# A change to a kernel

A Trainium2 kernel in raw Bass. Each change is traced through the code before it is run; then its result is given, and at the end why.

## The inputs

From the reference program:

~~~python
kernel_name = 'mk_prb_d4_jaxref_r8_d48a6e'
~~~

The reference program's inputs, by name, type and shape:

~~~text
L0_attn_x: float32 [4, 512, 128]
L0_attn_Wq: float32 [128, 128]
L0_attn_Wk: float32 [128, 128]
L0_attn_Wv: float32 [128, 128]
L0_attn_Wo: float32 [128, 128]
L0_attn_W_down_kv: float32 [128, 32]
L0_attn_W_up_k: float32 [32, 128]
L0_attn_W_up_v: float32 [32, 128]
L0_ffn_U1: float32 [128, 32]
L0_ffn_V1: float32 [32, 512]
L0_ffn_b1: float32 [512]
L0_ffn_U2: float32 [512, 32]
L0_ffn_V2: float32 [32, 128]
L0_ffn_b2: float32 [128]
L1_attn_u: float32 [128]
L1_attn_W: float32 [384, 128]
L1_attn_b: float32 [384]
L1_attn_gamma: float32 [128]
L1_attn_beta: float32 [128]
L1_ffn_w_gate: float32 [352, 128]
L1_ffn_w_up: float32 [352, 128]
L1_ffn_w_down: float32 [128, 352]
L2_attn_basis_q: float32 [32, 128]
L2_attn_phase_q: float32 [128, 32]
L2_attn_amp_q: float32 [128, 32]
L2_attn_basis_k: float32 [32, 128]
L2_attn_phase_k: float32 [128, 32]
L2_attn_amp_k: float32 [128, 32]
L2_attn_basis_v: float32 [32, 128]
L2_attn_phase_v: float32 [128, 32]
L2_attn_amp_v: float32 [128, 32]
L2_attn_basis_o: float32 [32, 128]
L2_attn_phase_o: float32 [128, 32]
L2_attn_amp_o: float32 [128, 32]
L2_ffn_router_w: float32 [128, 32]
L2_ffn_w_gate: float32 [32, 128, 96]
L2_ffn_w_up: float32 [32, 128, 96]
L2_ffn_w_down: float32 [32, 96, 128]
L2_ffn_sh_gate: float32 [128, 256]
L2_ffn_sh_up: float32 [128, 256]
L2_ffn_sh_down: float32 [256, 128]
L2_ffn_sh_gate_w: float32 [128, 1]
L3_attn_wq: float32 [128, 128]
L3_attn_bq: float32 [128]
L3_attn_wk: float32 [128, 128]
L3_attn_bk: float32 [128]
L3_attn_wv: float32 [128, 128]
L3_attn_bv: float32 [128]
L3_attn_wo: float32 [128, 128]
L3_attn_bo: float32 [128]
L3_attn_rot_cos: float32 [512, 4]
L3_attn_rot_sin: float32 [512, 4]
L3_ffn_Wg: float32 [128, 16]
L3_ffn_W1: float32 [16, 128, 256]
L3_ffn_b1: float32 [16, 256]
L3_ffn_W11: float32 [16, 128, 256]
L3_ffn_b11: float32 [16, 256]
L3_ffn_W2: float32 [16, 256, 128]
L3_ffn_b2: float32 [16, 128]
L3_ffn_Ws1: float32 [128, 512]
L3_ffn_bs1: float32 [512]
L3_ffn_Ws11: float32 [128, 512]
L3_ffn_bs11: float32 [512]
L3_ffn_Ws2: float32 [512, 128]
L3_ffn_bs2: float32 [128]
~~~

## The kernel

This version passes the check below. Parts that the changes do not touch are left out, as marked.

~~~python
import numpy as np
from contextlib import ExitStack
import concourse.bass as bass
from concourse import mybir
F32 = mybir.dt.float32
BF16 = mybir.dt.bfloat16
I32 = mybir.dt.int32
ALU = mybir.AluOpType
ACT = mybir.ActivationFunctionType
AX = mybir.AxisListType
NB, S, D = 4, 512, 128
NT = NB * S // 128
H, DH = 16, 8
C0 = 10000.0
MAGIC = 12582912.0
NEG = -3.0e38
CH2 = 26
CH3 = 36
class Queues:
    def __init__(self, nc, ctx):
        self.nc, self.ctx = nc, ctx
        self.names = ("pe", "dve", "act", "pool", "sp")
        self.sem = {n: ctx.enter_context(nc.semaphore("q_" + n)) for n in self.names}
        self.count = {n: 0 for n in self.names}
        self.todo = {n: [] for n in self.names}
        self.seen = {n: {} for n in self.names}
    def _waits(self, en, deps):
# ... lines 28 to 44 left out
        return out
    def _put(self, en, fn, deps, inc):
        waits = self._waits(en, deps)
        def go(e):
            for sem, val in waits:
                e.wait_ge(sem, val)
            ins = fn(e)
            if inc is not None:
                ins.then_inc(*inc)
        self.todo[en].append(go)
    def last(self, en):
        return (en, self.sem[en], self.count[en]) if self.count[en] else None
    def op(self, en, fn, *deps):
        self.count[en] += 1
        self._put(en, fn, deps, (self.sem[en], 1))
        return (en, self.sem[en], self.count[en])
    def quiet(self, en, fn, *deps):
        self._put(en, fn, deps, None)
    def group(self, name):
        return [name, self.ctx.enter_context(self.nc.semaphore("d_" + name)), 0]
    def dma(self, en, grp, out, in_, *deps, **kw):
        grp[2] += 16
        self._put(en, lambda e: e.dma_start(out, in_, **kw), deps, (grp[1], 16))
        return (grp[0], grp[1], grp[2])
    def wait_only(self, en, *deps):
        waits = self._waits(en, deps)
        def go(e):
            for sem, val in waits:
                e.wait_ge(sem, val)
        self.todo[en].append(go)
    def run(self, block):
        @block.tensor
        def _(e):
            for f in self.todo["pe"]:
                f(e)
        @block.vector
        def _(e):
            for f in self.todo["dve"]:
                f(e)
        @block.scalar
        def _(e):
            for f in self.todo["act"]:
                f(e)
        @block.gpsimd
        def _(e):
            for f in self.todo["pool"]:
                f(e)
        @block.sync
        def _(e):
            for f in self.todo["sp"]:
                f(e)
def program(nc, T, out):
    with ExitStack() as ctx:
        build(nc, ctx, T, out)
def build(nc, ctx, T, out):
    q = Queues(nc, ctx)
    def sb(name, shape, dt=F32):
        return ctx.enter_context(nc.sbuf_tensor(name, shape, dt))
    def dve(fn, *deps, chain=True):
        return q.op("dve", fn, *deps, q.last("dve") if chain else None)
    def act(fn, *deps, chain=True):
        return q.op("act", fn, *deps, q.last("act") if chain else None)
    def pool(fn, *deps, chain=True):
        return q.op("pool", fn, *deps, q.last("pool") if chain else None)
    def pe(fn, *deps):
        return q.op("pe", fn, *deps)
    def peq(fn, *deps):
        q.quiet("pe", fn, *deps)
    def mm(o, l, r, st=True, sp=True):
        return lambda e: e.matmul(o, l, r, start=st, stop=sp)
    def copy(en, o, i, *deps, chain=True):
        if en == "act":
            return act(lambda e: e.copy(o, i), *deps, chain=chain)
        if en == "pool":
            return pool(lambda e: e.tensor_copy(o, i), *deps, chain=chain)
        return dve(lambda e: e.tensor_copy(o, i), *deps, chain=chain)
    def tt(o, a, b, op, *deps, chain=True):
        return dve(lambda e: e.tensor_tensor(o, a, b, op), *deps, chain=chain)
    def ts(o, a, s1, s2, op0, op1, *deps, chain=True):
        if op1 is None:
            return dve(lambda e: e.tensor_scalar(o, a, s1, None, op0), *deps, chain=chain)
        return dve(lambda e: e.tensor_scalar(o, a, s1, s2, op0, op1), *deps, chain=chain)
    def stt(o, a, s, b, op0, op1, *deps, chain=True):
        return dve(lambda e: e.scalar_tensor_tensor(out=o, in0=a, scalar=s, in1=b, op0=op0, op1=op1),
                   *deps, chain=chain)
    def actf(o, i, f, *deps, chain=True, **kw):
        return act(lambda e: e.activation(o, i, f, **kw), *deps, chain=chain)
    X = sb("X", [128, NT, D])
    XN = sb("XN", [128, NT, D])
    XT = sb("XT", [128, NB * S])
    YT = XN[:, :, :].rearrange("p n d -> p (n d)")
    RA = sb("RA", [128, 22528])
    RB = sb("RB", [128, 13824])
    PR = [RA[:, 12288 + 2048 * i:12288 + 2048 * i + 2048].rearrange("p (a k) -> p a k", a=4) for i in range(5)]
    identb = sb("identb", [128, 128], BF16)
    nmx = sb("nmx", [128, 3, 16])
    ms = sb("ms", [128, 2, 48], BF16)
    mr = sb("mr", [128, 16])
    mT = sb("mT", [48, 2, 128], BF16)
    QK = sb("QK", [128, 2, 512])
    parts = sb("parts", [128, 3, 2, 512], BF16)
    Vs = sb("Vs", [128, 2, 4, 168])
    V9 = Vs[:, :, :, 0:144].rearrange("p u k (h s) -> p u k h s", s=9)
    OT4 = sb("OT4", [128, 512])
    Otok = sb("Otok", [128, 4, 128])
    OTf = sb("OTf", [128, 512])
    R = sb("R", [128, 512])
    rl = sb("rl", [128, 4, 4])
# ... lines 153 to 155 left out
    st = sb("st", [128, NT, 6])
# ... lines 157 to 165 left out
    PS = ctx.enter_context(nc.psum_tensor("PS", [128, 8, 512], F32))
    bank = [PS[:, i, :] for i in range(8)]
    free = [[] for _ in range(8)]
    stk = RA[:, 0:8192].bitcast(BF16).rearrange("p (u w h t) -> p u w h t", u=4, w=2, h=4)
    g_x = q.group("x")
    t_x = q.dma("sp", g_x, X[:, :, :], T["L0_attn_x"].rearrange("b s d -> (b s) d").rearrange("(n p) d -> p n d", p=128))
# ... lines 172 to 191 left out
    b2c = bsm[:, 4:5]
    q.dma("sp", g_w0, b1c, T["L0_ffn_b1"].rearrange("(c p) -> p c", p=128), allow_slow_non_contiguous=True)
    t_w0 = q.dma("sp", g_w0, b2c, T["L0_ffn_b2"].rearrange("(p c) -> p c", c=1))
    Dk = RB[:, 0:2048].rearrange("p (a k) -> p a k", a=4)
    Y = RB[:, 2048:4096].rearrange("p (u j k) -> p u j k", u=2, j=2)
    g_d = q.group("dec")
    t_dec = q.dma("sp", g_d, Dk, T["k_decay"].rearrange("(a p) k -> p a k", p=128))
    t_ib = pool(lambda e: e.tensor_copy(identb[:, :], ident[:, :]), t_c)
    oneb = sb("oneb", [128, 48], BF16)
    t_ones = pool(lambda e: e.memset(oneb[:, :], 1.0))
    d_ones = nc.dram_tensor("d_ones", (3, 4, 512), BF16, kind="Internal").ap()
    t_ones = q.dma("sp", q.group("ones"), d_ones.rearrange("c h t -> (c h t)").rearrange("(p k) -> p k", p=128), oneb[:, :], t_ones)
    t_vz = pool(lambda e: e.memset(Vs[:, :, :, :], 0.0))
    t_vo = pool(lambda e: e.memset(V9[:, :, :, :, 8], 1.0), t_vz)
    def stats(src, deps):
        for n in range(NT):
            dve(lambda e, n=n: e.bn_stats(st[:, n, :], src[:, n, :]), deps, chain=False)
        t = q.last("dve")
        for n in range(NT):
            dve(lambda e, n=n: e.bn_aggr(mv[:, n, :], st[:, n, :]), t, chain=False)
        t = ts(sd[:, :], mv[:, :, 1], 1e-5, None, ALU.add, None)
        t = act(lambda e: e.sqrt(sd[:, :], sd[:, :]), t)
        return dve(lambda e: e.reciprocal(rs[:, :], sd[:, :]), t)
    def norm(src, dst, deps):
        t = stats(src, deps)
        toks = []
        for n in range(NT):
            toks.append(ts(dst[:, n, :], src[:, n, :], mv[:, n, 0:1], rs[:, n:n + 1], ALU.subtract, ALU.mult, t, chain=False))
        return toks
    def transpose4(bk, srcs, deps):
        for j, s in enumerate(srcs):
            fn = lambda e, j=j, s=s: e.transpose(bank[bk][0:s.shape[-1], j * 128:j * 128 + s.shape[0]], s, ident[0:s.shape[0], 0:s.shape[0]])
            if j == len(srcs) - 1:
                t = pe(fn, deps, free[bk], t_c)
            else:
                peq(fn, deps, free[bk], t_c)
        return t
    def to_features(src, dst, toks, more=None):
        res = []
        for i in range(4):
            bk = 4 + i
            t = transpose4(bk, [src[:, 4 * i + j, :] for j in range(4)], toks[4 * i:4 * i + 4])
            t = copy("act" if i % 2 else "dve", dst[:, 512 * i:512 * i + 512], bank[bk], t, more, chain=False)
            free[bk] = [t]
            res.append(t)
        return res
    def back_to_x(b, src, dep, bk):
        t = transpose4(bk, [src[:, 128 * j:128 * j + 128] for j in range(4)], [dep])
        xv = X[:, 4 * b:4 * b + 4, :].rearrange("p n d -> p (n d)")
        t2 = tt(xv, bank[bk], xv, ALU.add, t)
        free[bk] = [t2]
        return t, t2
    scr = [nc.dram_tensor(f"scr{i}", (128, 3, 2, 512), BF16, kind="Internal").ap() for i in range(8)]
    scr3 = [nc.dram_tensor(f"scr3{i}", (8, 3, 2, 16, 16, 32), BF16, kind="Internal").ap() for i in range(4)]
    scm = [nc.dram_tensor(f"scm{i}", (3, 4, 512), BF16, kind="Internal").ap() for i in range(32)]
    def split_to_dram(layer, b, toks):
        g1 = q.group(f"s{layer * 4 + b}")
        t = pool(lambda e: e.tensor_copy(parts[:, 0, :, :], QK[:, :, :]), toks)
        t = pool(lambda e: e.tensor_tensor(QK[:, :, :], QK[:, :, :], parts[:, 0, :, :], ALU.subtract), t)
        t = pool(lambda e: e.tensor_copy(parts[:, 1, :, :], QK[:, :, :]), t)
        t = pool(lambda e: e.tensor_tensor(parts[:, 2, :, :], QK[:, :, :], parts[:, 1, :, :], ALU.subtract), t)
        if layer < 2:
            t_w = q.dma("sp", g1, scr[layer * 4 + b], parts[:, :, :, :], t)
        else:
            for g in range(16):
                t_w = q.dma("sp", g1, scr3[b][:, :, :, :, g, :].rearrange("d c w h t -> d (c w h) t"),
                            parts[8 * g:8 * g + 8, :, :, :].rearrange("p c w (h t) -> p (c w h) t", t=32), t)
        return t, t_w
    g_stk = [q.group(f"k{i}") for i in range(4)]
    def stack(layer, n, t_w, wait_buf):
        b, u = n // 4, n % 4
        g2 = g_stk[u]
        for c in range(9):
            for w in range(2):
                part = c // 3 if w == 0 else c % 3
                if layer < 2:
                    src = scr[layer * 4 + b][32 * u:32 * u + 32, part, w, :].rearrange("(h d) t -> d h t", d=8)
                else:
                    src = scr3[b][:, part, w, 4 * u:4 * u + 4, :, :].rearrange("d h g t -> d h (g t)")
                t_r = q.dma("sp", g2, stk[8 * c:8 * c + 8, u, w, :, :], src, t_w, wait_buf)
        if layer:
            t_r = q.dma("sp", g2, stk[72:75, u, 1, :, :], d_ones, t_ones, wait_buf)
        return t_r
    def spin(g):
        try:
            next(g)
            return True
        except StopIteration:
            return False
    def value_group(st, b, hg, finish):
        t1 = copy("act", OT4[:, :], bank[6], st["pv"], st.get("ot4"), chain=False)
        free[6] = [t1]
        yield
        t = transpose4(7, [OT4[:, 128 * j:128 * j + 128] for j in range(4)], [t1])
        st["ot4"] = t
        v = bank[7].rearrange("p (a h s) -> p a h s", a=4, s=32)
        t2 = dve(lambda e: e.reciprocal(rl[:, :, :], v[:, :, :, 8]), t, st.get("rl"), chain=False)
        o = Otok[:, :, 32 * hg:32 * hg + 32].rearrange("p a (h d) -> p a h d", d=8)
        for a in range(4):
            t3 = tt(o[:, a, :, :], v[:, a, :, 0:8], rl[:, a, :].unsqueeze(2).broadcast_to([128, 4, 8]), ALU.mult, t2, st.get("otok"), chain=False)
        st["rl"] = t3
        free[7] = [t3]
        if hg < 3:
            return
        yield
        t = transpose4(7, [Otok[:, j, :] for j in range(4)], [t3])
        st["otok"] = t
        if st["layer"] < 3:
            t = copy("act", OTf[:, :], bank[7], t, st.get("otf"), chain=False)
        else:
            t = copy("act", OTf[:, :].rearrange("p (t g) -> p g t", g=16), bank[7].rearrange("p (g t) -> p g t", g=16), t, st.get("otf"), chain=False)
        free[7] = [t]
        yield
        for x in finish(b, t, st):
            yield
    def attention(layer, prep, finish, begin, moe=None, steps=0):
        st = {"layer": layer}
        st_free = {}
        slot_free = [[begin] for _ in range(6)]
        pt_slot = [RB[:, 4096 + 2048 * i:4096 + 2048 * i + 2048].rearrange("p (a k) -> p a k", a=4) for i in range(4)] + PR[3:5]
        p_free = [[begin] for _ in range(3)]
        y_free = [None, None]
        nm_free = {}
        running, loading = [], []
        written = {}
        ready = {}
        vready = {}
        exp_t, evac_t, m_ready = {}, {}, {}
        total = 64
        lidx = 0 if layer == 0 else layer - 1
        def unit(n):
            return (n // 4) % 4, n % 4
        def value_matmuls(g, slots):
            b = g // 4
            for kt in range(4):
                for j in range(4):
                    n = 4 * g + j
                    fn = mm(bank[6][32 * j:32 * j + 32, :], Vs[:, b % 2, kt, 9 * (n % 16):9 * (n % 16) + 32], slots(n)[:, kt, :], kt == 0, kt == 3)
                    if kt == 3 and j == 3:
                        t = pe(fn, evac_t[n], vready[b], free[6])
                    else:
                        peq(fn, evac_t[n], vready[b], free[6])
            st["pv"] = t
            st[("v", b % 2)] = t
            running.append(value_group(st, b, g % 4, finish))
            return t
        def maxima(g):
            m = nmx[:, g % 3, :]
            k = ms[:, g % 2, :]
            t = pool(lambda e: e.tensor_copy(k[:, 0:16], m), st["nm"], st.get(("ms", g % 2)))
            t = pool(lambda e: e.tensor_tensor(mr[:, :], m, k[:, 0:16], ALU.subtract), t)
            t = pool(lambda e: e.tensor_copy(k[:, 16:32], mr[:, :]), t)
            t = pool(lambda e: e.tensor_tensor(k[:, 32:48], mr[:, :], k[:, 16:32], ALU.subtract), t)
            nm_free[g % 3] = t
            yield
            o = bank[7].bitcast(BF16)[0:48, 0:128]
            t = pe(lambda e: e.transpose(o, k, identb[:, :]), t, free[7], t_ib)
            st[("ms", g % 2)] = t
            t = copy("act", mT[:, g % 2, :], o, t, st.get(("mt", g % 2)), chain=False)
            free[7] = [t]
            gm = q.group(f"m{lidx * 16 + g}")
            i = (lidx - 1) * 16 + g
            t = q.dma("sp", gm, scm[i].rearrange("c h (a t) -> (c h a) t", a=4), mT[:, g % 2, :], t)
            st[("mt", g % 2)] = t
            u, h = unit(4 * g)
            m_ready[g] = q.dma("sp", gm, stk[72:75, u, 0, h:h + 4, :], scm[i], t, begin)
        def scores0(n, u):
            u3, h = unit(n)
            nb = n % 4
            for j in range(2):
                qt = 2 * u + j
                t = pe(mm(bank[qt], stk[0:72, u3, 0, h, 128 * qt:128 * qt + 128], stk[0:72, u3, 1, h, :]), ready[n // 4], free[qt])
            src = PS[:, 2 * u:2 * u + 2, :]
            t1 = ts(Y[:, u, :, :], src, C0, -C0, ALU.min, ALU.max, t, y_free[u], chain=False)
            free[2 * u], free[2 * u + 1] = [t1], [t1]
            for j in range(2):
                qt = 2 * u + j
                t2 = dve(lambda e, j=j, qt=qt, u=u: e.tensor_tensor_reduce(
                    out=Y[:, u, j, :], in0=Y[:, u, j, :], in1=Dk[:, qt, :], scale=1.0, scalar=NEG,
                    op0=ALU.mult, op1=ALU.max, accum_out=mx[:, nb, qt:qt + 1]), t1, t_dec, nm_free.get((nb, u)), chain=False)
            st[("y", u)] = ts(nm[:, nb, 2 * u:2 * u + 2], mx[:, nb, 2 * u:2 * u + 2], -1.0, None, ALU.mult, None, t2, chain=False)
            st_free[n // 4] = q.last("pe")
        def exps0(n, u):
            pb, nb = n % 3, n % 4
            for j in range(2):
                qt = 2 * u + j
                t4 = actf(PR[pb][:, qt, :], Y[:, u, j, :], ACT.Exp, st[("y", u)], p_free[pb], chain=False, bias=nm[:, nb, qt:qt + 1])
            exp_t.setdefault(n, []).append(t4)
            y_free[u] = t4
            nm_free[(nb, u)] = t4
        def turn0(n, u):
            pb = n % 3
            sl = pt_slot[n % 6]
            for kt in (2 * u, 2 * u + 1):
                bk = 4 + kt % 2
                for qt in range(4):
                    fn = lambda e, qt=qt, kt=kt, bk=bk: e.transpose(bank[bk][:, 128 * qt:128 * qt + 128], PR[pb][:, qt, 128 * kt:128 * kt + 128], ident[:, :])
                    if qt == 3:
                        t = pe(fn, exp_t[n], free[bk])
                    else:
                        peq(fn, exp_t[n], free[bk])
                t = copy("act", sl[:, kt, :], bank[bk], t, slot_free[n % 6], chain=False)
                free[bk] = [t]
                evac_t.setdefault(n, []).append(t)
            p_free[pb] = [q.last("pe")]
        def stage0(n, k):
            for u in range(2):
                if n < total:
                    scores0(n, u)
                if 0 <= k < total:
                    turn0(k, u)
                if n < total:
                    exps0(n, u)
        def rowmax(n, qt):
            u, h = unit(n)
            g = n // 4
            t = pe(mm(bank[0], stk[0:72, u, 0, h, 128 * qt:128 * qt + 128], stk[0:72, u, 1, h, :]), ready[n // 4], free[0])
            c = 4 * (n % 4) + qt
            t = dve(lambda e: e.tensor_reduce(nmx[:, g % 3, c:c + 1], bank[0], AX.X, ALU.max, negate=True),
                    t, nm_free.get(g % 3), chain=False)
            free[0] = [t]
            st["nm"] = t
            if n % 4 == 3 and qt == 3:
                loading.append(maxima(g))
        def weights(n, kt):
            u, h = unit(n)
            t = pe(mm(bank[1], stk[0:75, u, 1, h, 128 * kt:128 * kt + 128], stk[0:75, u, 0, h, :]), m_ready[n // 4], free[1])
            t = actf(PR[n % 5][:, kt, :], bank[1], ACT.Exp, t, slot_free[n % 5], chain=False)
            free[1] = [t]
            evac_t.setdefault(n, []).append(t)
            st_free[n // 4] = q.last("pe")
        def stage2(n, k):
            for i in range(4):
                if n < total:
                    rowmax(n, i)
                if 0 <= k < total:
                    weights(k, i)
                advance((4 * n + i + 1) / (4.0 * (total + 6)))
        def advance(share):
            while st["steps"] < share * steps and spin(moe):
                st["steps"] += 1
        def load(b):
            old = st.get("tw")
            for x in prep(b, st):
                if st.get("tw") is not old:
                    written[b] = st["tw"]
                yield
            written[b] = st["tw"]
            vready[b] = st["tv"]
        lag = 2 if layer == 0 else 8
        nslot = 6 if layer == 0 else 5
        slots = (lambda n: pt_slot[n % 6]) if layer == 0 else (lambda n: PR[n % 5])
        st["steps"] = 0
        for x in load(0):
            pass
        ready[0] = stack(lidx, 0, written[0], begin)
        advance(0.06)
        for n in range(total + lag + 2):
            k = n - lag
            if n < total:
                if n % 16 == max(1, lag - 2) and n // 16 + 1 < 4:
                    loading.append(load(n // 16 + 1))
                u = n // 4 + 1
                if n % 4 == 0 and u < 16:
                    ready[u] = stack(lidx, u, written[u // 4], [st_free.get(u - 4), begin])
            (stage0 if layer == 0 else stage2)(n, k)
            if k >= 4 and k % 4 == 0 and k <= total:
                t = value_matmuls(k // 4 - 1, slots)
                for j in range(4):
                    slot_free[(k - 4 + j) % nslot] = [t]
            if k == total:
                advance(2.0)
            for gs in (loading, running):
                for g in list(gs):
                    if not spin(g):
                        gs.remove(g)
        while running:
            for g in list(running):
                if not spin(g):
                    running.remove(g)
    tn = norm(X, XN, [t_x])
    xt = to_features(XN, XT, tn)
    t_wkv = tt(W4[:, 1, :], W4[:, 1, :], W4[:, 2, :], ALU.add, t_c)
    def bs(b):
        return slice(512 * b, 512 * b + 512)
# ... lines 477 to 480 left out
    for b in range(4):
        t = pe(mm(bank[0][0:32, :], U1, XT[:, bs(b)]), xt[b], t_w0, free[0])
        tp = copy("dve", R[0:32, :], bank[0][0:32, :], t, tprev)
        free[0] = [tp]
        hg = []
        for c in range(4):
# ... lines 487 to 489 left out
            hg.append(t)
        tprev = q.last("pe")
        for c in range(4):
            th = pe(mm(bank[3][0:32, :], U2[:, c, :], Hb[:, c, :], c == 0, c == 3), hg[c], free[3])
        t = copy("dve", R[32:64, :], bank[3][0:32, :], th, tprev)
        free[3] = [t]
        t2 = copy("dve", OT4[0:32, :], R[32:64, :], t, tprev)
        t = pe(mm(bank[0], V2, OT4[0:32, :]), t2, free[0])
        tprev = t
        t = ts(YT[:, bs(b)], bank[0], b2c, None, ALU.add, None, t, xt)
        free[0] = [t]
    y0 = t
    def prep0(b, st):
        buf, w_v = b % 2, st.get(("v", b % 2))
        sc = float(np.float32(1.0) / (np.sqrt(np.float32(128.0)) + np.float32(1e-8)))
        t = pe(mm(bank[7], W4[:, 0, :], XT[:, bs(b)]), xt[b], t_c, free[7])
        t1 = act(lambda e: e.mul(QK[:, 0, :], bank[7], sc), t, st.get("qk"))
        free[7] = [t1]
        yield
        t = pe(mm(bank[7], W4[:, 1, :], XT[:, bs(b)]), t_wkv, free[7])
        t2 = copy("act", R[:, :], bank[7], t, st.get("r"), tprev)
        free[7] = [t2]
        yield
        t = pe(mm(bank[7][0:32, :], wdn, R[:, :]), t2, t_w0, free[7])
        st["r"] = t
        t2 = copy("act", lat, bank[7][0:32, :], t, st.get("lat"))
        free[7] = [t2]
        yield
        t = pe(mm(bank[7], Wuk, lat), t2, free[7])
        t3 = copy("act", QK[:, 1, :], bank[7], t)
        free[7] = [t3]
        tq, st["tw"] = split_to_dram(0, b, [t1, t3, st.get("parts")])
        st["qk"], st["parts"] = tq, st["tw"]
        yield
        for j in range(4):
            t = pe(mm(bank[7][:, 128 * j:128 * j + 128], lat[:, 128 * j:128 * j + 128], Wuv), free[7])
        st["lat"] = t
        tv = copy("dve", V9[:, buf, :, :, 0:8], bank[7].rearrange("p (a h d) -> p a h d", a=4, d=8), t, w_v, t_vo)
        free[7] = [tv]
# ... lines 529 to 531 left out
    def finish0(b, dep, state):
        t = pe(mm(bank[7], W4[:, 3, :], OTf[:, :]), dep, free[7])
        state["otf"] = t
        t = tt(fin[:, :], bank[7], YT[:, bs(b)], ALU.add, t, state.get("fin"))
        free[7] = [t]
        yield
        t, t2 = back_to_x(b, fin, t, 7)
        state["fin"] = t
        xdone.append(t2)
    fin = sb("fin", [128, 512])
    attention(0, prep0, finish0, y0)
    pe_end0 = q.last("pe")
    act_end0 = q.last("act")
    dve_end0 = q.last("dve")
    g_w1 = q.group("w1")
    Wl1 = W4
# ... lines 548 to 553 left out
    q.dma("sp", g_w1, uu, T["L1_attn_u"].rearrange("(p c) -> p c", c=1))
    t_w1 = q.dma("sp", g_w1, bl1, T["L1_attn_b"].rearrange("(c p) -> p c", p=128), allow_slow_non_contiguous=True)
    wg_r = RB[:, 0:384].rearrange("p (c k) -> p c k", c=3)
    wu_r = RB[:, 384:768].rearrange("p (c k) -> p c k", c=3)
# ... lines 558 to 577 left out
    XM = RA[:, 16640:18688].rearrange("p (n d) -> p n d", n=16)
# ... lines 579 to 581 left out
        bk = 4 + i
        t = transpose4(bk, [XM[:, 4 * i + j, :] for j in range(4)], tn2[4 * i:4 * i + 4])
        t = ts(XT[:, bs(i)], bank[bk], gam, bet, ALU.mult, ALU.add, t, t_w1)
        free[bk] = [t]
# ... lines 586 to 589 left out
    free[0] = [t_wt1]
# ... lines 591 to 594 left out
    SC = RA[:, 16400:16432].rearrange("p (u k) -> p u k", u=2)
# ... lines 596 to 617 left out
        t1 = dve(lambda e, t_=t_, sc=sc: e.tensor_tensor_scan(
            sc, RA[:, 16 * t_:16 * t_ + 16], RA[:, 8192 + 16 * t_:8192 + 16 * t_ + 16], 0.0, ALU.mult, ALU.subtract),
            ta, tcp, t_in, chain=False)
# ... lines 621 to 650 left out
        free[0] = [t]
# ... lines 652 to 654 left out
    free[0] = [t_wq]
# ... lines 656 to 658 left out
    for b in range(4):
        tb = []
        for j in range(4):
# ... lines 662 to 666 left out
            free[u] = [t]
            t = tt(hs[:, u, :], hs[:, u, :], bank[2 + u][:, 0:352], ALU.mult, t, tu)
            free[2 + u] = [t]
            t = quant(hq[:, u, :], hs[:, u, :], 22, qv[:, 0:352], qm[:, 0:352], qsc[:, 0:44], [t, hfree[u]])
            hs_free[u] = t
            t = transpose4(4 + u, [hq[:, u, 128 * c:128 * c + (128 if c < 2 else 96)] for c in range(3)], [t])
            hfree[u] = t
            copy("act", hT[:, 0:2, 128 * j:128 * j + 128], bank[4 + u][:, 0:256].rearrange("p (c k) -> p c k", c=2), t, hT_free)
# ... lines 675 to 677 left out
        for c in range(3):
            m = 128 if c < 2 else 96
            t = pe(mm(bank[6], wdT[0:m, c, :], hT[0:m, c, :], c == 0, c == 2), tb, free[6])
        hT_free = t
        ys = D1[:, 1:513, b, 0]
        t = tt(fin[:, :], bank[6], ys, ALU.subtract, t, t_rec)
        free[6] = [t]
        back_to_x(b, fin, t, 7)
    x1 = q.last("dve")
    pe1, act1, dve1 = q.last("pe"), q.last("act"), q.last("dve")
    w2g = RB[:, 0:3328]
    w2u = RB[:, 3328:6656]
    w2d = RB[:, 6656:9984].rearrange("p (c k) -> p c k", c=CH2)
    g_w2 = q.group("w2")
    for dst, n, shn in ((w2g, "w_gate", "sh_gate"), (w2u, "w_up", "sh_up")):
# ... lines 693 to 711 left out
    TWO_PI = 2.0 * np.pi
# ... lines 713 to 720 left out
    stt(rr, nn, -c3, rr, ALU.mult, ALU.add)
    ts(rr, rr, np.float32(3.1415925).item(), np.float32(-3.1415925).item(), ALU.min, ALU.max)
    t = actf(nn, rr, ACT.Sin, q.last("dve"), scale=0.5)
    tt(nn, nn, nn, ALU.mult, t)
    ts(nn, nn, -2.0, 1.0, ALU.mult, ALU.add)
# ... lines 726 to 735 left out
    free[0] = free[1] = [t_wt2]
# ... lines 737 to 739 left out
    LG = RA[:, 12288:14336]
    RT = RA[0:33, 14336:14848]
    EP = RA[:, 14848:15640].bitcast(BF16)
    def routing(ne, k, w, ncol, wdeps, xt, prior, extra, bias):
        L = LG[:, 0:16 * 40].rearrange("p (n e) -> p n e", n=16)
        E = LG[:, 640:640 + 16 * 36].rearrange("p (n e) -> p n e", n=16)
        M = LG[:, 1280:1280 + 16 * 40].rearrange("p (n e) -> p n e", n=16)
# ... lines 747 to 756 left out
        for n in range(16):
            t = dve(lambda e, n=n: e.max(M8[:, n, :], L[:, n, 0:ne + ex]), chain=(n == 0))
        mxv = M8[:, :, 0:1]
        t = dve(lambda e: e.memset(M8[:, :, k:8], NEG))
# ... lines 761 to 765 left out
        tt(E[:, :, 0:ne], E[:, :, 0:ne], M[:, :, 0:ne], ALU.mult, t)
        dve(lambda e: e.tensor_reduce(sd[:, :], E[:, :, 0:ne], AX.X, ALU.add))
        dve(lambda e: e.reciprocal(rs[:, :], sd[:, :]))
        t = tt(E[:, :, 0:ne], E[:, :, 0:ne], rs[:, :].unsqueeze(2).broadcast_to([128, 16, ne]), ALU.mult)
        if extra is not None:
            for i in range(4):
                t2 = transpose4(2 + i % 2, [E[:, 4 * i + j, 0:ncol] for j in range(4)], [t])
                t2 = copy("act", RT[0:ncol, :], bank[2 + i % 2][0:ncol, :], t2, q.last("pe"))
                free[2 + i % 2] = [t2]
                t2 = pe(mm(bank[4], extra, RT[0:ncol, :]), t2, free[4])
# ... lines 776 to 778 left out
        lv = L[:, :, 0:ncol]
        pv = EP[:, 0:48 * ncol].rearrange("p (n c e) -> p n c e", n=16, c=3)
        ts(ev, ev, 0.5, None, ALU.mult, None, q.last("pe"))
        copy("dve", pv[:, :, 0, :], ev)
        tt(lv, ev, pv[:, :, 0, :], ALU.subtract)
        copy("dve", pv[:, :, 1, :], lv)
        t = tt(pv[:, :, 2, :], lv, pv[:, :, 1, :], ALU.subtract)
        for i in range(4):
            bk = 2 + i % 2
            o = bank[bk].bitcast(BF16)[0:3 * ncol, 0:512]
            for j in range(4):
                t2 = pe(lambda e, i=i, j=j, o=o: e.transpose(o[:, 128 * j:128 * j + 128], EP[:, 3 * ncol * (4 * i + j):3 * ncol * (4 * i + j) + 3 * ncol], identb[:, :]), t, free[bk], t_ib)
            t2 = copy("act", RTb[0:3 * ncol, bs(i)], o, t2)
            free[bk] = [t2]
        return t2
    def experts(nch, wg, wu, wd, sel, ncol, gated, bg, bu, first, deps, ydep, y):
        fr_a = [None, None]
        fr_t = [None, None]
        for b in range(4):
            back = {}
            for i in range(nch + 1):
                if i < nch:
                    u = i % 2
                    cs = slice(128 * i, 128 * i + 128)
                    tg = pe(mm(bank[2], wg[:, cs], XT[:, bs(b)]), deps, free[2])
                    kw = {} if bg is None else {"bias": bg[:, i:i + 1]}
                    t_th = actf(th_[:, u, :], bank[2], ACT.Tanh, tg, fr_t[u], chain=False, scale=0.5, **kw)
                    yield
                    tu = pe(mm(bank[3], wu[:, cs], XT[:, bs(b)]), free[3])
                    yield
                    dst = ac_[:, u, :]
                    if gated(i):
                        tc = pe(mm(bank[4], sel(i), RTb[0:3 * ncol, bs(b)]), free[4])
                        t = copy("act", dst, bank[4], tc, fr_a[u], chain=False)
                        free[4] = [t]
                        if bu is None:
                            t = tt(dst, bank[3], dst, ALU.mult, tu, t, chain=False)
                        else:
                            t = stt(dst, bank[3], bu[:, i:i + 1], dst, ALU.add, ALU.mult, tu, t, chain=False)
                    else:
                        t = ts(dst, bank[3], bu[:, i:i + 1], 0.5, ALU.add, ALU.mult, tu, fr_a[u], chain=False)
                    free[3] = [t]
                    if bg is None:
                        t = tt(dst, bank[2], dst, ALU.mult, t, tg, t_th, chain=False)
                    else:
                        t = stt(dst, bank[2], bg2(i), dst, ALU.add, ALU.mult, t, tg, t_th, chain=False)
                    free[2] = [t, t_th]
                    t = stt(dst, th_[:, u, :], 1.0, dst, ALU.add, ALU.mult, t, chain=False)
                    fr_t[u] = t
                    back[i] = t
                if i >= 1:
                    k = i - 1
                    fr_a[k % 2] = t = pe(mm(bank[5], wd[:, k, :], ac_[:, k % 2, :], k == 0, k == nch - 1), back[k], free[5])
                    if k == nch - 1:
                        if first:
                            t = copy("dve", YT[:, bs(b)], bank[5], t, ydep)
                        else:
                            t = tt(YT[:, bs(b)], bank[5], YT[:, bs(b)], ALU.add, t, ydep)
                        free[5] = [t]
                        y.append(t)
                yield
    sel2f = RA[:, 15640:15640 + 3328]
    sel2 = RB[:, 9984:9984 + 1664].bitcast(BF16)
    g_sel2 = q.group("sel2")
    t_sel2 = q.dma("sp", g_sel2, sel2f[0:99, :], T["k_sel2"], dve1, act1, pe1)
    t_sel2 = copy("pool", sel2[0:99, :], sel2f[0:99, :], t_sel2)
    t_rt = routing(32, 4, rw, 33, [t_w2a], xt, [pe1], None, None)
    y2 = []
    moe2 = experts(CH2, w2g, w2u, w2d, lambda i: sel2[0:99, 128 * i:128 * i + 128], 33, lambda i: True, None, None, True,
                   [t_w2, t_sel2, t_rt, xt], [xt], y2)
    resT = R[0:96, :]
    def prep2(b, st):
        buf, w_v = b % 2, st.get(("v", b % 2))
        t = pe(mm(bank[7][0:96, :], baT2[:, 0:96], XT[:, bs(b)]), xt[b], t_wt2, free[7])
        t0 = copy("act", resT[:, :], bank[7][0:96, :], t, st.get("res"))
        free[7] = [t0]
        yield
        t = pe(mm(bank[7], wT2[0:32, :], resT[0:32, :]), t0, free[7])
        t1 = act(lambda e: e.mul(QK[:, 0, :], bank[7], DH ** -0.5), t, st.get("qk"))
        free[7] = [t1]
        yield
        t = pe(mm(bank[7], wT2[32:64, :], resT[32:64, :]), free[7])
        t3 = copy("act", QK[:, 1, :], bank[7], t)
        free[7] = [t3]
        tq, st["tw"] = split_to_dram(1, b, [t1, t3, st.get("parts")])
        st["qk"], st["parts"] = tq, st["tw"]
        yield
        for j in range(4):
            t = pe(mm(bank[7][:, 128 * j:128 * j + 128], resT[64:96, 128 * j:128 * j + 128], wT2[64:96, :]), free[7])
        st["res"] = t
        tv = copy("dve", V9[:, buf, :, :, 0:8], bank[7].rearrange("p (a h d) -> p a h d", a=4, d=8), t, w_v)
        free[7] = [tv]
        st["tv"] = tv
    x2 = []
    def finish2(b, dep, state):
        t = pe(mm(bank[7][0:32, :], baT2[:, 96:128], OTf[:, :]), dep, free[7])
        state["otf"] = t
        t = copy("dve", lat, bank[7][0:32, :], t, state.get("lat"))
        free[7] = [t]
        yield
        t = pe(mm(bank[7], woT2[:, :], lat), t, free[7])
        state["lat"] = t
        t = tt(fin[:, :], bank[7], YT[:, bs(b)], ALU.add, t, y2[b], state.get("fin"))
        free[7] = [t]
        yield
        t, t2 = back_to_x(b, fin, t, 7)
        state["fin"] = t
        x2.append(t2)
    attention(2, prep2, finish2, [q.last(n) for n in ("pe", "dve", "act", "pool")], moe2, 4 * (3 * CH2 + 1))
    pe2 = q.last("pe")
    w3g = RB[:, 0:4608]
    w3u = RB[:, 4608:9216]
    w3d = RB[:, 9216:13824].rearrange("p (c k) -> p c k", c=CH3)
    g_w3 = q.group("w3")
    for dst, n, shn in ((w3g, "W1", "Ws1"), (w3u, "W11", "Ws11")):
        q.dma("act", g_w3, dst[:, 0:4096].rearrange("p (e i) -> p e i", e=16), T["L3_ffn_" + n].rearrange("e h i -> h e i"), pe2)
        q.dma("act", g_w3, dst[:, 4096:4608], T["L3_ffn_" + shn], pe2)
    q.dma("act", g_w3, w3d[:, 0:32, :], T["L3_ffn_W2"].rearrange("e i h -> (e i) h").rearrange("(c p) h -> p c h", p=128), pe2)
    t_w3 = q.dma("act", g_w3, w3d[:, 32:36, :], T["L3_ffn_Ws2"].rearrange("(c p) h -> p c h", p=128), pe2)
    pe2b, act2b, dve2b = q.last("pe"), q.last("act"), q.last("dve")
    g_w3a = q.group("w3a")
    for i, n in enumerate("qkvo"):
        q.dma("sp", g_w3a, W4[:, i, :], T["L3_attn_w" + n], pe2b, dve2b)
    brow = row1[:, 0:512]
    for i, n in enumerate("qkv"):
        q.dma("sp", g_w3a, brow[:, 128 * i:128 * i + 128], T["L3_attn_b" + n].rearrange("(p c) -> p c", p=1))
    wg3 = wsm[:, 64:80]
    q.dma("sp", g_w3a, wg3, T["L3_ffn_Wg"], pe2b)
    b3g, b3u = wsm[:, 96:132], wsm[:, 132:168]
    for c, n in enumerate(("1", "11")):
        q.dma("sp", g_w3a, W5[0:32, c, :], T["L3_ffn_b" + n].rearrange("e (u h) -> (e u) h", u=2), pe2b)
        q.dma("sp", g_w3a, W5[32:36, c, :], T["L3_ffn_bs" + n].rearrange("(c p) -> c p", p=128), pe2b)
    b2w = W5[0:16, 2, :]
    q.dma("sp", g_w3a, b2w, T["L3_ffn_b2"], pe2b)
    bo_, bs2_ = bsm[:, 16:17], bsm[:, 17:18]
    q.dma("sp", g_w3a, bo_, T["L3_attn_bo"].rearrange("(p c) -> p c", c=1))
# ... lines 915 to 924 left out
    ones = R[0:1, :]
    t_on = pool(lambda e: e.memset(ones, 1.0), pe2b)
    tp = transpose4(0, [W4[:, i, :] for i in range(4)], [t_w3a])
    copy("dve", fin[:, 0:256], bank[0][:, 0:256], tp)
    t = copy("dve", wT[:, 256:512], bank[0][:, 256:512], tp)
    free[0] = [t]
# ... lines 931 to 946 left out
    free[1] = [t_b3]
# ... lines 948 to 953 left out
    def bg2(i):
        return b3g[:, i:i + 1]
# ... lines 956 to 958 left out
    t_sel3 = q.dma("sp", g_sel3, sel3f[0:48, :], T["k_sel3"], pe2b, dve2b, act2b)
    t_sel3 = copy("pool", sel3[0:48, :], sel3f[0:48, :], t_sel3)
    t_rt = routing(16, 2, wg3, 16, [t_w3a], xt, [pe2b], b2w, bsum)
    y3 = []
    moe3 = experts(CH3, w3g, w3u, w3d, lambda i: sel3[0:48, 128 * (i // 2):128 * (i // 2) + 128], 16, lambda i: i < 32, b3h, b3u, False,
                   [t_w3, t_sel3, t_rt, xt, t_bs, t_b3], [xt], y3)
    def prep3(b, st):
        buf, w_v = b % 2, st.get(("v", b % 2))
        t1 = None
        for w in range(2):
            peq(mm(bank[7], wr3[:, w, :], XT[:, bs(b)], True, False), xt[b], t_wr, t_on, free[7])
            t = pe(mm(bank[7], br3[:, 128 * w:128 * w + 128], ones[:, :], False, True))
            sc = 1.0 / float(np.float32(np.sqrt(8))) if w == 0 else 1.0
            t1 = act(lambda e, w=w, sc=sc: e.mul(QK[:, w, :], bank[7], sc), t, st.get("qk"))
            free[7] = [t1]
            yield
        tq, st["tw"] = split_to_dram(2, b, [t1, st.get("parts")])
        st["qk"], st["parts"] = tq, st["tw"]
        yield
        for j in range(4):
            peq(mm(bank[7][:, 128 * j:128 * j + 128], XT[:, 512 * b + 128 * j:512 * b + 128 * j + 128], wT3[:, 0, :], True, False), free[7])
            t = pe(mm(bank[7][:, 128 * j:128 * j + 128], ones[:, 0:128], brow[:, 256:384], False, True))
        v7 = bank[7].rearrange("p (a k g d) -> p a k g d", a=4, k=4, g=4)
        vo = V9[:, buf, :, :, :].rearrange("p k (a r) s -> p a k r s", r=4)
        first = True
        for r in range(4):
            for g in range(4):
                tv = copy("dve" if r % 2 else "act", vo[32 * g:32 * g + 32, :, :, r, 0:8], v7[32 * r:32 * r + 32, :, :, g, :], t, w_v, chain=False)
        free[7] = [q.last("dve"), q.last("act")]
        st["tv"] = [q.last("dve"), q.last("act")]
    x3 = []
    def finish3(b, dep, state):
        t = pe(mm(bank[7], wT3[:, 1, :], OTf[:, :]), dep, free[7])
        state["otf"] = t
        t = tt(fin[:, :], bank[7], YT[:, bs(b)], ALU.add, t, y3[b], state.get("fin"))
        free[7] = [t]
        yield
        t, t2 = back_to_x(b, fin, t, 7)
        state["fin"] = t
        x3.append(t2)
    attention(3, prep3, finish3, [q.last(n) for n in ("pe", "dve", "act", "pool")], moe3, 4 * (3 * CH3 + 1))
    return store(q, nc, ctx, out, X, [x3])
def store(q, nc, ctx, out, X, deps):
    g = q.group("out")
    t = q.dma("sp", g, out.rearrange("b s d -> (b s) d").rearrange("(n p) d -> p n d", p=128), X[:, :, :], deps)
    q.wait_only("sp", t)
    block = ctx.enter_context(nc.Block())
    q.run(block)
_INS = ['L0_attn_x', 'L0_attn_Wq', 'L0_attn_Wk', 'L0_attn_Wv', 'L0_attn_Wo', 'L0_attn_W_down_kv', 'L0_attn_W_up_k',
        'L0_attn_W_up_v', 'L0_ffn_U1', 'L0_ffn_V1', 'L0_ffn_b1', 'L0_ffn_U2', 'L0_ffn_V2', 'L0_ffn_b2',
        'L1_attn_u', 'L1_attn_W', 'L1_attn_b', 'L1_attn_gamma', 'L1_attn_beta', 'L1_ffn_w_gate', 'L1_ffn_w_up',
        'L1_ffn_w_down', 'L2_attn_basis_q', 'L2_attn_phase_q', 'L2_attn_amp_q', 'L2_attn_basis_k', 'L2_attn_phase_k',
        'L2_attn_amp_k', 'L2_attn_basis_v', 'L2_attn_phase_v', 'L2_attn_amp_v', 'L2_attn_basis_o', 'L2_attn_phase_o',
        'L2_attn_amp_o', 'L2_ffn_router_w', 'L2_ffn_w_gate', 'L2_ffn_w_up', 'L2_ffn_w_down', 'L2_ffn_sh_gate',
        'L2_ffn_sh_up', 'L2_ffn_sh_down', 'L2_ffn_sh_gate_w', 'L3_attn_wq', 'L3_attn_bq', 'L3_attn_wk', 'L3_attn_bk',
        'L3_attn_wv', 'L3_attn_bv', 'L3_attn_wo', 'L3_attn_bo', 'L3_attn_rot_cos', 'L3_attn_rot_sin', 'L3_ffn_Wg',
        'L3_ffn_W1', 'L3_ffn_b1', 'L3_ffn_W11', 'L3_ffn_b11', 'L3_ffn_W2', 'L3_ffn_b2', 'L3_ffn_Ws1', 'L3_ffn_bs1',
        'L3_ffn_Ws11', 'L3_ffn_bs11', 'L3_ffn_Ws2', 'L3_ffn_bs2']
def constants():
    i = np.arange(S, dtype=np.float32)
    decay = np.exp(np.float32(-0.01 * 0.01) * np.abs(i[:, None] - i[None, :])).astype(np.float32)
    r = np.arange(CH2 * 128)
    sel2 = (np.minimum(r // 96, 32)[None, :] == np.arange(99)[:, None] % 33).astype(np.float32)
    r = np.arange(16 * 128)
    sel3 = ((r // 128)[None, :] == np.arange(48)[:, None] % 16).astype(np.float32)
    return {"k_ident": np.eye(128, dtype=np.float32), "k_decay": decay, "k_sel2": sel2, "k_sel3": sel3}
def kernel(**inputs):
    import numpy as _np
# ... lines 1027 to 1031 left out
    for name in _INS:
        a = _np.ascontiguousarray(inputs[name])
        arrays[f"in_{name}"] = a
        args[name] = nc.dram_tensor(f"in_{name}", a.shape, _mybir.dt.from_np(a.dtype), kind="ExternalInput").ap()
    for name, a in constants().items():
        arrays[name] = a
        args[name] = nc.dram_tensor(name, a.shape, _mybir.dt.from_np(a.dtype), kind="ExternalInput").ap()
    o = nc.dram_tensor("out_0", (NB, S, D), _mybir.dt.float32, kind="ExternalOutput").ap()
# ... lines 1040 to 1043 left out
~~~

## The check

Each version is built for the chip and then run in the instruction-level simulator with its race detector on. The run must end, and the outputs must be finite and agree with the reference within bounds. A version can fail by a data race, a semaphore race, a deadlock, NaN or inf, wrong values, a read of memory that it has not written, or a refusal by the build. The simulator fills memory that was never written with NaN and refuses most reads of bytes that still belong to an earlier tile.

## Change 1, to the kernel above

~~~diff
--- before.py
+++ after.py
@@ -279,8 +279,8 @@
         except StopIteration:
             return False
     def value_group(st, b, hg, finish):
-        t1 = copy("act", OT4[:, :], bank[6], st["pv"], st.get("ot4"), chain=False)
-        free[6] = [t1]
+        t1 = copy("act", OT4[:, :], bank[st["pvb"]], st["pv"], st.get("ot4"), chain=False)
+        free[st["pvb"]] = [t1]
         yield
         t = transpose4(7, [OT4[:, 128 * j:128 * j + 128] for j in range(4)], [t1])
         st["ot4"] = t
@@ -305,7 +305,7 @@
         for x in finish(b, t, st):
             yield
     def attention(layer, prep, finish, begin, moe=None, steps=0):
-        st = {"layer": layer}
+        st = {"layer": layer, "pvb": 6 if layer == 0 else 7}
         st_free = {}
         slot_free = [[begin] for _ in range(6)]
         pt_slot = [RB[:, 4096 + 2048 * i:4096 + 2048 * i + 2048].rearrange("p (a k) -> p a k", a=4) for i in range(4)] + PR[3:5]
@@ -326,11 +326,11 @@
             for kt in range(4):
                 for j in range(4):
                     n = 4 * g + j
-                    fn = mm(bank[6][32 * j:32 * j + 32, :], Vs[:, b % 2, kt, 9 * (n % 16):9 * (n % 16) + 32], slots(n)[:, kt, :], kt == 0, kt == 3)
+                    fn = mm(bank[st["pvb"]][32 * j:32 * j + 32, :], Vs[:, b % 2, kt, 9 * (n % 16):9 * (n % 16) + 32], slots(n)[:, kt, :], kt == 0, kt == 3)
                     if kt == 3 and j == 3:
-                        t = pe(fn, evac_t[n], vready[b], free[6])
+                        t = pe(fn, evac_t[n], vready[b], free[st["pvb"]])
                     else:
-                        peq(fn, evac_t[n], vready[b], free[6])
+                        peq(fn, evac_t[n], vready[b], free[st["pvb"]])
             st["pv"] = t
             st[("v", b % 2)] = t
             running.append(value_group(st, b, g % 4, finish))
@@ -405,11 +405,12 @@
         def rowmax(n, qt):
             u, h = unit(n)
             g = n // 4
-            t = pe(mm(bank[0], stk[0:72, u, 0, h, 128 * qt:128 * qt + 128], stk[0:72, u, 1, h, :]), ready[n // 4], free[0])
+            bk = 6 * (qt % 2)
+            t = pe(mm(bank[bk], stk[0:72, u, 0, h, 128 * qt:128 * qt + 128], stk[0:72, u, 1, h, :]), ready[n // 4], free[bk])
             c = 4 * (n % 4) + qt
-            t = dve(lambda e: e.tensor_reduce(nmx[:, g % 3, c:c + 1], bank[0], AX.X, ALU.max, negate=True),
+            t = dve(lambda e: e.tensor_reduce(nmx[:, g % 3, c:c + 1], bank[bk], AX.X, ALU.max, negate=True),
                     t, nm_free.get(g % 3), chain=False)
-            free[0] = [t]
+            free[bk] = [t]
             st["nm"] = t
             if n % 4 == 3 and qt == 3:
                 loading.append(maxima(g))
@@ -807,15 +808,18 @@
                     tu = pe(mm(bank[3], wu[:, cs], XT[:, bs(b)]), free[3])
                     yield
                     dst = ac_[:, u, :]
+                    t = tu
                     if gated(i):
                         tc = pe(mm(bank[4], sel(i), RTb[0:3 * ncol, bs(b)]), free[4])
                         t = copy("act", dst, bank[4], tc, fr_a[u], chain=False)
                         free[4] = [t]
+                        yield
                         if bu is None:
                             t = tt(dst, bank[3], dst, ALU.mult, tu, t, chain=False)
                         else:
                             t = stt(dst, bank[3], bu[:, i:i + 1], dst, ALU.add, ALU.mult, tu, t, chain=False)
                     else:
+                        yield
                         t = ts(dst, bank[3], bu[:, i:i + 1], 0.5, ALU.add, ALU.mult, tu, fr_a[u], chain=False)
                     free[3] = [t]
                     if bg is None:
@@ -884,7 +888,7 @@
         t, t2 = back_to_x(b, fin, t, 7)
         state["fin"] = t
         x2.append(t2)
-    attention(2, prep2, finish2, [q.last(n) for n in ("pe", "dve", "act", "pool")], moe2, 4 * (3 * CH2 + 1))
+    attention(2, prep2, finish2, [q.last(n) for n in ("pe", "dve", "act", "pool")], moe2, 4 * (4 * CH2 + 1))
     pe2 = q.last("pe")
     w3g = RB[:, 0:4608]
     w3u = RB[:, 4608:9216]
@@ -996,7 +1000,7 @@
         t, t2 = back_to_x(b, fin, t, 7)
         state["fin"] = t
         x3.append(t2)
-    attention(3, prep3, finish3, [q.last(n) for n in ("pe", "dve", "act", "pool")], moe3, 4 * (3 * CH3 + 1))
+    attention(3, prep3, finish3, [q.last(n) for n in ("pe", "dve", "act", "pool")], moe3, 4 * (4 * CH3 + 1))
     return store(q, nc, ctx, out, X, [x3])
 def store(q, nc, ctx, out, X, deps):
     g = q.group("out")
~~~

### Trace

1. The hunks in order:
 - `value_group`: the OT4 copy reads `bank[st["pvb"]]` and sets `free[st["pvb"]]`.
 - `attention`: `pvb` is 6 for layer 0, 7 for layers 2 and 3.
 - `value_matmuls`: 16 matmuls into `bank[pvb]`, waiting `free[pvb]`.
 - `rowmax`: alternates banks 0 and 6 by `bk = 6 * (qt % 2)`.
 - `experts`: `t = tu` and one extra `yield` in each arm.
 - two step totals: `4 * (4 * CH2 + 1)` and `4 * (4 * CH3 + 1)`.

2. Layer 0: `pvb` is 6, so the bank expressions equal the old ones. `stage0` never calls `rowmax`. Layer 0 is unchanged.

3. `rowmax`: for qt = 0, 1, 2, 3, `bk` is 0, 6, 0, 6. Each matmul waits `free[bk]` and the DVE reduce sets it. `bk` is local to each call and the lambda closes over that call's value. In layers 2 and 3 the value product has left bank 6, so bank 6 has only these users plus the earlier drain, whose token is in `free[6]`. `st["nm"]` holds the last DVE token, and DVE retires in order per its strict FIFO. `nmx` columns are distinct. Closed by `free[bk] = [t]`.

4. `experts`: do the counts agree? Per b, each i < nch now yields 3 times inside plus once at the end, 4; the final i = nch yields once. That gives 4·nch + 1 per batch, times 4, which equals the new totals. Can another user take bank 2, 3 or 4 across the new yield? Interleaved code uses banks 0, 6, 1 and 7; none is shared. In `free[3]` and `free[2]` the tokens are set after the yield, but only the same generator reads them. `t = tu` is overwritten in both arms. Closed.

5. Bank 7 now carries the value product in layers 2 and 3, beside `maxima`, `prep2`/`prep3`, the transposes of `value_group` and `finish`. Between `value_matmuls` and the OT4 copy, is `free[7]` updated? `value_matmuls` ends with `st["pv"] = t` and `running.append(value_group(...))`; it does not touch `free[7]`. The update `free[st["pvb"]] = [t1]` happens at the generator's first spin. That spin comes in `for gs in (loading, running)`, so every loading generator steps before it.

6. Which loaders step then? lag is 8, so `k >= 4 and k % 4 == 0` gives n = 12, 16, 20, ... `maxima(g)` is appended at n % 4 == 3 and spun once in that iteration (the pool ops). Its second step, at n % 4 == 0, runs `e.transpose(o, k, identb)` with `o = bank[7].bitcast(BF16)[0:48, 0:128]`. At n = 12: `value_matmuls(0)` writes bank 7; `maxima(2)` then transposes over partitions 0-47, fp32 columns 0-63; the ACT copy to `mT` follows; only then comes the OT4 copy of bank 7.

7. Is that overwrite a race? The transpose follows the value matmuls on TensorE, and the Trainium skill's TensorE page says matmuls start and complete in program order. The `mT` copy waits for the transpose and sits before the OT4 copy in the ACT queue, and ScalarE is strict FIFO. So the OT4 copy is ordered after the overwrite: at n = 12 this is ordered, with wrong contents. The denominators in rows 8 and 40 become pieces of split row maxima. Row 40 comes from the third bf16 residual, which is sometimes zero, so an infinite reciprocal is possible there.

8. A middle trip, n = 24 (k = 16, group 3). `load(2)` was appended at n = 22 (22 % 16 = 6) and takes its third step at n = 24: `mm(bank[7], wT2[32:64, :], resT[32:64, :])` replaces the entire bank after `value_matmuls(3)`. The ACT copy into `QK[:, 1, :]` precedes the OT4 copy, so this is again ordered but overwritten.

9. Next, the running list. Group 3 has hg = 3 and spins at n = 24 (OT4), 25 (first transpose), 26 (Otok transpose), 27 (`finish2` first part), 28 (`finish2` second part). At n = 28 k = 20, so `value_matmuls(4)` writes bank 7 and appends its generator behind group 3's. `running` then spins group 3 first: `t = pe(mm(bank[7], woT2[:, :], lat), t, free[7])`, followed by the DVE read `tt(fin[:, :], bank[7], ...)` and `free[7] = [t]`. Group 4 then emits `copy("act", OT4[:, :], bank[st["pvb"]], st["pv"], st.get("ot4"), chain=False)`.

10. What does that ACT copy wait for? `st["pv"]` is the last matmul of group 4, earlier than the `woT2` matmul. `st["ot4"]` is an older transpose. With `chain=False` there is no further dependency, and `free[7]` is not in the list. The preceding ACT `mT` copy waits on `maxima`'s transpose and on an older DMA out of `mT`, both also emitted before the `woT2` matmul. Nothing after that matmul feeds ACT before this copy. So a TensorE write and a ScalarE read of bank 7, all four quadrants, have no order, and neither does the DVE read of `fin` against the ACT read. The PSUM page states that any two of these engines on one bank and quadrant at once raise a collision.

11. Could the omitted `_waits` body add order? It receives only the listed tokens, and none covers the `woT2` matmul. The same pattern returns at n = 44 and 60 and in layer 3, where `finish3`'s second part is `back_to_x`'s PE transposes into bank 7.

12. Weighing. Bank 7 is overwritten before it is evacuated from n = 12 on, which would give wrong or non-finite numbers if the run ended. The unordered PE write against the ACT read at n = 28 stands on every schedule and needs no particular data, and the race detector sees it while the program runs. An infinity from row 40 is the chief rival, since it depends on the residual bits. The forecast is a data race on PSUM bank 7, met before the output comparison.

Verdict before the run: it fails with a data race (chance of passing: 3 in 100).

### Result

The version produced NaN or inf.

~~~text
NonfiniteError: rl has 8 nonfinite elements, 0.1953125%
~~~

## Trying a fix

Steps 6 to 8 found it. Bank 7 is overwritten before the OT4 copy, so the reciprocal writing `rl` reads no true denominators; the 8 nonfinite elements fit step 7's zero residual in row 40. The copy must be emitted directly behind its matmuls, before any generator steps.

~~~diff
--- before.py
+++ after.py
@@ -280,6 +280,5 @@
             return False
     def value_group(st, b, hg, finish):
-        t1 = copy("act", OT4[:, :], bank[st["pvb"]], st["pv"], st.get("ot4"), chain=False)
-        free[st["pvb"]] = [t1]
+        t1 = st["pvc"]
         yield
         t = transpose4(7, [OT4[:, 128 * j:128 * j + 128] for j in range(4)], [t1])
@@ -333,4 +332,6 @@
                         peq(fn, evac_t[n], vready[b], free[st["pvb"]])
             st["pv"] = t
+            st["pvc"] = copy("act", OT4[:, :], bank[st["pvb"]], t, st.get("ot4"), chain=False)
+            free[st["pvb"]] = [st["pvc"]]
             st[("v", b % 2)] = t
             running.append(value_group(st, b, g % 4, finish))
~~~

The next writer of bank 7 now finds the OT4 copy's token in `free[7]`, and every later writer comes behind it on TensorE, which also orders the `woT2` matmul of step 10. The previous group set `st["ot4"]` three trips before the new copy, so OT4 is free, and all generator steps keep their trips. Waits point only to operations emitted earlier, so no deadlock is expected. The remaining risk is a second fault in left-out lines or in the alternation of banks 0 and 6. Chance of passing: 90 in 100.

The patched version passed the check.

The patched version passed, though it was not run on a chip. It cures the fault and keeps the split of banks. It gives up only the copy's later place in the ACT queue, in layer 0 too. Swapping `(loading, running)` would leave n = 28 open. The first try's "reads no true denominators" is too wide: at n = 12 only partitions 0-47, fp32 columns 0-63, are replaced.

## Why change 1 failed

The deciding rule is the code's own: `free[bk]` must carry the drain before another user of the bank writes. `value_matmuls` left that to a later generator step. Layer 0 was safe because its bank 6 had no other user, and before the change this held in layers 2 and 3 as well. A chip would be harmed too: the overwrite is in the emitted program order, and PSUM writes land in issue order.

The trace in hindsight. Step 12 went wrong. Steps 5 to 7 found the overwrite and its path to the reciprocal, yet step 12 put the n = 28 race first because it "stands on every schedule and needs no particular data". It did not set trip 12 before trip 28. `rl` for group 0 is computed at n = 13, and an overwrite comes again at n = 16 and 20, all before n = 28. At n = 12 alone 64 denominators in row 40 are replaced with split residuals, so "sometimes zero" needed a count over elements and trips. Step 12's "met before the output comparison" did not ask whether `rl` is examined earlier.

The race of steps 9 to 11 is supported by the printed dependencies: the group 4 OT4 copy waits on `st["pv"]` and not on the `woT2` matmul. No run shows it. The patched version does not have it. At n = 28 `value_matmuls(4)` emits the copy and sets `free[7]` before group 3 takes its step, so the `woT2` matmul waits for the copy.

To carry over. When an accumulator moves to a bank that other generators use, check that its drain enters `free` before any of them is stepped. When several faults follow, rank them by the loop trip that meets each first, counting how often data can produce a zero denominator.
